# A change to a kernel

A Trainium2 kernel in raw Bass. Each change is traced through the code before it is run; then its result is given, and at the end why.

## The inputs

The reference program's inputs, by name, type and shape:

~~~text
x: float32 [4, 256, 256]
ctx_1024: float32 [4, 256, 128]
g_xattn: float32 [1]
g_ffn: float32 [1]
L0_xattn_Wq: float32 [128, 128]
L0_xattn_bq: float32 [128]
L0_xattn_Wk: float32 [128, 128]
L0_xattn_bk: float32 [128]
L0_ffn_gate_w: float32 [64, 256]
L0_ffn_mask_up_w: float32 [8, 256, 8]
L0_ffn_gate_proj_w: float32 [8, 176, 256]
L0_ffn_up_proj_w: float32 [8, 176, 256]
L0_ffn_down_proj_w: float32 [8, 256, 176]
L0_ffn_inv_map: int32 [8, 8]
~~~

## The kernel

This version passes the check below. Parts that the changes do not touch are left out, as marked.

~~~python
from contextlib import ExitStack
import numpy as np
import concourse.bass as bass
from concourse import mybir
ALU = mybir.AluOpType
ACT = mybir.ActivationFunctionType
AX = mybir.AxisListType
F32 = mybir.dt.float32
F16 = mybir.dt.float16
I32 = mybir.dt.int32
P = 128
B, L, D = 4, 256, 256
C = 128
E, G, GS, INNER = 64, 8, 8, 176
T = B * L // P
TB = L // P
KD = D // P
CH = 512
NCH = B * L // CH
TC = CH // P
BC = CH // L
GI = G * INNER
NJ = GI // P
SG = 5
# ... lines 25 to 31 stand in the diff
def mu_segments():
    out = []
# ... lines 34 to 40 left out
K_ID, K_NEG, K_IOTA, K_END = 0, P, P + 1, P + 2
def constants():
    c = np.zeros((P, K_END), np.float32)
    c[:, K_ID:K_ID + P] = np.eye(P)
# ... lines 45 to 56 stand in the diff
        def sem(name):
            return ctx.enter_context(nc.semaphore(name))
        ctx_sb = sb("ctx_sb", [P, B * L])
        wqk_sb, bqk_sb = sb("wqk_sb", [P, 2, C]), sb("bqk_sb", [P, 2])
        gates_sb, tg = sb("gates_sb", [P, 2]), sb("tg", [P, 2])
        cst = sb("cst", [P, K_END])
        x_sb = sb("x_sb", [P, T, D])
# ... lines 64 to 68 left out
        down_hl = sb("down_hl", [P, NJ, 2, D], F16)
# ... lines 70 to 74 left out
        mu_hi = sb("mu_hi", [P, 2, 2, INNER], F16)
        mu = sb("mu", [P, 2, GI], F16)
# ... lines 77 to 94 stand in the diff
        top8 = sb("top8", [P, T, 8])
        weT = sb("weT", [E, B * L])
        fexp, live = score, rest
# ... lines 98 to 135 stand in the diff
        s_wlo = [[sem(f"{name}{piece}_lo_ready") for piece in range(2)] for name in ("gate", "up")]
# ... lines 137 to 143 stand in the diff
        dve_step, pool_step = sem("dve_step"), sem("pool_step")
        SEG = mu_segments()
        DOWN_PIECES = [(n * NJ // 4, (n + 1) * NJ // 4) for n in range(4)]
        MU_BANK = (4, 5)
        WARM_UP = 34
        ident = cst[:, K_ID:K_ID + P]
        neg_mu = cst[:, K_NEG:K_NEG + 1]
        xv = x.rearrange("b (t p) d -> p (b t) d", p=P)
# ... lines 152 to 156 left out
        def _(sp):
            def weights(w, piece):
                name, src = (("gate", gateT), ("up", upT))[w]
# ... lines 160 to 179 stand in the diff
            sp.wait_ge(s_st, 16 * T)
        @block.tensor
        def _(pe):
            def split_mm(dst, lhi, llo, rhi, rlo, start, stop):
                pe.matmul(dst, lhi, rhi, start=start, stop=False)
                pe.matmul(dst, lhi, rlo, start=False, stop=False)
# ... lines 186 to 193 stand in the diff
                    i = pe.matmul(bank[ENERGY[b]][:, t * L:(t + 1) * L], qT[:, m:m + P], kT[:, b * L:(b + 1) * L],
                                  start=True, stop=True)
                i.then_inc(s_e, 1)
            def transpose_batch(b, src, dst_bank, done):
                for k in range(KD):
                    for t in range(TB):
# ... lines 200 to 222 stand in the diff
                pe.wait_ge(s_x2lo, BC * (ch + 1))
# ... lines 224 to 231 left out
            def we_transpose(ch):
                pe.wait_ge(s_we, ch + 1)
                for t in range(TC):
                    i = pe.transpose(bank[ROUTE_T][0:E, t * P:(t + 1) * P], we[:, ch * TC + t, :], ident)
                i.then_inc(s_weT, 1)
            def gather(ch):
# ... lines 238 to 244 left out
                i.then_inc(s_fl, 1)
            def stack_transpose(ch):
# ... lines 247 to 265 stand in the diff
                if n >= 2:
# ... lines 267 to 273 left out
            def tile_x(ch, w, c, par, used):
                if used is not None:
                    pe.wait_ge((s_silu, s_a)[w], used)
# ... lines 277 to 280 left out
            def tile_soft(ch, w, c, s, par):
# ... lines 282 to 295 stand in the diff
            pe.wait_ge(ld["wqk"], 16)
            pe.wait_ge(ld["ctx0"], 16)
            project(0)
            pe.wait_ge(s_kc, 1)
# ... lines 300 to 311 stand in the diff
            pe.wait_ge(s_kc, 2)
            pe.wait_ge(s_qc, 2)
            energy(2)
            energy(3)
            xh2_transpose(0)
            xh2_transpose(1)
            logits(0)
            pe.wait_ge(s_wlo[0][0], KD)
            tile_x(0, 0, 0, 0, None)
            pe.wait_ge(s_wlo[1][0], KD)
            tile_x(0, 1, 0, 0, None)
# ... lines 323 to 367 stand in the diff
                        unit(1, 2 * i + h, s, (NJ + h) % 2, NJ + 2 * i + h - 1)
            unit(1, NJ - 1, 1, (2 * NJ - 1) % 2, 2 * NJ - 2)
            def down_tile(t, h, used):
# ... lines 371 to 382 stand in the diff
            pe.wait_ge(s_ahi, NJ)
            pe.wait_ge(s_alo, NJ)
# ... lines 385 to 389 left out
            pe.wait_ge(s_ahi, NCH * NJ)
            pe.wait_ge(s_alo, NCH * NJ)
# ... lines 392 to 395 left out
        def _(act):
            act.dma_start(ctx_sb[:, 0:CH], ctxT[:, 0:CH]).then_inc(ld["ctx0"], 16)
# ... lines 398 to 404 stand in the diff
                for t in range(b * TB, (b + 1) * TB):
                    act.activation(att[:, t, :], bank[ENERGY[b]][:, (t % TB) * L:(t % TB + 1) * L], ACT.Exp,
                                   bias=rmax[:, t:t + 1], accum_out=rsum[:, t:t + 1]).then_inc(s_exp, 1)
# ... lines 408 to 423 stand in the diff
                    n = ch * TC + t
                    act.activation(score[:, n, :], bank[ROUTE][:, t * E:(t + 1) * E], ACT.Exp,
                                   bias=lmax[:, n:n + 1], accum_out=lsum[:, n:n + 1]).then_inc(s_lexp, 1)
            def weT_copy(ch):
                act.wait_ge(s_weT, ch + 1)
                act.copy(weT[:, ch * CH:(ch + 1) * CH], bank[ROUTE_T][0:E, :]).then_inc(s_weTc, 1)
            def flat_exp(ch):
                act.wait_ge(s_fl, ch + 1)
                act.activation(fexp[:, ch * TC:(ch + 1) * TC, :].rearrange("p t e -> p (t e)"),
# ... lines 433 to 444 stand in the diff
                act.copy(w_hi[w][:, :, cols], w32[w][:, :, cols]).then_inc(s_whi[w], 1)
            def down_hi(n):
                c = slice(*DOWN_PIECES[n])
                act.copy(down_hl[:, c, 0, :], down32[:, c, :]).then_inc(s_dhi, 1)
            def mu_high(n):
# ... lines 450 to 452 left out
                    act.wait_ge(s_mu, n - 1)
# ... lines 454 to 524 stand in the diff
                    n = 2 * i + (NJ + h)
# ... lines 526 to 528 left out
        def _(pool):
            def clear(tile):
                return pool.memset(tile.bitcast(F32) if tile.dtype == F16 else tile, 0.0)
            def reciprocal_root(var, rstd, src, b, batches, ready, done):
                r = slice(b * TB, (b + batches) * TB)
                pool.wait_ge(ready, b + batches)
                step(pool.tensor_scalar(var[:, r], src[:, r, 1], EPS, None, ALU.add))
                pool.tensor_tensor(rstd[:, r], var[:, r], half[:, 0:batches * TB], ALU.pow).then_inc(done, batches)
            steps = [0]
            def step(instruction):
                steps[0] += 1
                instruction.then_inc(pool_step, 1)
                pool.wait_ge(pool_step, steps[0])
            def weight_lo(w, piece, k):
                pool.wait_ge(s_whi[w], piece + 1)
# ... lines 544 to 554 stand in the diff
                    pool.tensor_scalar(att[:, t, :], att[:, t, :], rinv[:, t:t + 1], tg[:, 0:1],
                                       ALU.mult, ALU.mult).then_inc(s_att[b // BC], 1)
            def activation_low(n, c, par, tok):
# ... lines 558 to 570 stand in the diff
            for pad, mask in ((pad_hi, mask_hi), (pad_lo, mask_lo)):
                for s, first in ((0, 0), (1, 1)):
                    for k in range(KD):
                        g0 = BASE[s] + first
                        dst = pad[:, k, s, :].rearrange("p (g w) -> p g w", w=P)[:, first:SG, 0:3 * COPY]
                        dst = dst.rearrange("p g (r c) -> p g r c", r=3)[:, :, :, 0:GS]
# ... lines 577 to 582 stand in the diff
            step(pool.tensor_tensor(inv_f[:, :], inv_f[:, :], inv_n[:, :], ALU.add))
            step(pool.tensor_scalar(inv_f[:, :], inv_f[:, :], 0.0, float(E - 1), ALU.max, ALU.min))
# ... lines 585 to 610 stand in the diff
                                       ALU.subtract).then_inc(s_dlo, 1)
# ... lines 612 to 617 left out
        def _(dve):
            steps = [0]
            def step(instruction):
                steps[0] += 1
                instruction.then_inc(dve_step, 1)
                dve.wait_ge(dve_step, steps[0])
# ... lines 624 to 630 left out
                i.then_inc(done, 1)
# ... lines 632 to 645 stand in the diff
                dve.tensor_reduce(rmax[:, b * TB:(b + 1) * TB],
                                  bank[ENERGY[b]][:, :].rearrange("p (t n) -> p t n", t=TB), AX.X, ALU.max,
                                  negate=True).then_inc(s_rmax, 1)
            def sum_reciprocal(b):
                dve.wait_ge(s_exp, (b + 1) * TB)
                dve.reciprocal(rinv[:, b * TB:(b + 1) * TB], rsum[:, b * TB:(b + 1) * TB]).then_inc(s_rinv, 1)
            def scale_att(b):
                sum_reciprocal(b)
                dve.wait_ge(s_rinv, b + 1)
                for t in range(b * TB, (b + 1) * TB):
# ... lines 656 to 665 stand in the diff
                for t in range(b * TB, (b + 1) * TB):
                    i = dve.tensor_scalar(xh2[:, t, :], x_sb[:, t, :], mv2[:, t, 0:1], rstd2[:, t:t + 1],
                                          ALU.subtract, ALU.mult)
                i.then_inc(s_xh2, 1)
# ... lines 670 to 676 stand in the diff
                dve.tensor_reduce(lmax[:, ch * TC:(ch + 1) * TC],
                                  bank[ROUTE][:, 0:TC * E].rearrange("p (t e) -> p t e", t=TC), AX.X, ALU.max,
                                  negate=True).then_inc(s_lmax, 1)
            def top_scores(ch):
                r, tiles = slice(ch * TC, (ch + 1) * TC), range(ch * TC, (ch + 1) * TC)
                dve.wait_ge(s_lexp, (ch + 1) * TC)
# ... lines 683 to 689 left out
                for t in tiles:
# ... lines 691 to 715 stand in the diff
                    i = dve.tensor_copy(stk[:, r, s, COPY:2 * COPY], src)
# ... lines 717 to 725 stand in the diff
                dve.tensor_tensor(w_lo[w][:, k, cols], w32[w][:, k, cols], w_hi[w][:, k, cols],
                                  ALU.subtract).then_inc(s_wlo[w][piece], 1)
            def mu_stack(n):
                s, slot, a, z = SEG[n]
                dve.wait_ge(s_muhi, n + 1)
                dve.scalar_tensor_tensor(mu[:, :, a:z], mu_hi[:, n % 2, :, 0:z - a], neg_mu,
# ... lines 732 to 810 stand in the diff
           L0_ffn_mask_up_w, L0_ffn_gate_proj_w, L0_ffn_up_proj_w, L0_ffn_down_proj_w, L0_ffn_inv_map):
    import concourse.bacc as bacc
    from concourse.bass_utils import run_bass_kernel_spmd
    inv = np.ascontiguousarray(L0_ffn_inv_map).reshape(-1)
    if inv.dtype.itemsize == 8:
        inv = inv.view(np.int32)[::2]
# ... lines 817 to 822 stand in the diff
        "gateT": np.asarray(L0_ffn_gate_proj_w).reshape(GI, D).T,
        "upT": np.asarray(L0_ffn_up_proj_w).reshape(GI, D).T,
        "downT": np.asarray(L0_ffn_down_proj_w).transpose(0, 2, 1).reshape(GI, D),
        "maskgwT": np.concatenate([np.asarray(L0_ffn_mask_up_w).transpose(1, 0, 2).reshape(D, E),
# ... lines 827 to 833 stand in the diff
    args = [nc.dram_tensor(k, v.shape, mybir.dt.from_np(v.dtype), kind="ExternalInput").ap()
# ... lines 835 to 839 left out
~~~

## The check

Each version is built for the chip and then run in the instruction-level simulator with its race detector on. The run must end, and the outputs must be finite and agree with the reference within bounds. A version can fail by a data race, a semaphore race, a deadlock, NaN or inf, wrong values, a read of memory that it has not written, or a refusal by the build. The simulator fills memory that was never written with NaN and refuses most reads of bytes that still belong to an earlier tile. The race detector takes semaphore waits and drains, with what follows from them, as order. Queue order serves between TensorE's matmuls and transposes, except in the row-tile case below; on another engine it does not order a compute instruction's write after an earlier compute instruction's read, whatever the distance. It also counts as data races, when nothing orders them, two engines on one PSUM bank and 32-partition quadrant, reads included; two matmuls from different row tiles of one tiling mode into one bank and quadrant; and two Pool instructions in which different Q7 cores both read or both write the same 16 partitions, the cores being counted from each operand's start partition. A wait on an engine's compute instruction covers its earlier compute instructions. Most reads of SBUF or PSUM bytes last written under another tensor's name are refused, padding included.

## Change 1, to the kernel above

~~~diff
--- before.py
+++ after.py
@@ -25,7 +25,6 @@
 COPY = SG * GS
 BASE = (0, G - SG)
 SPLIT = 6
-SC_SCALE = 256.0
 EPS = 1e-5
 TINY = 2.0 ** -40
 EDGE = SPLIT * P
@@ -45,12 +44,12 @@
     c[COPY:2 * COPY, K_NEG] = -1.0
     c[:, K_IOTA] = np.arange(P)
     return c
-def indicator():
-    c = np.zeros((2 * G, GI), np.float32)
-    for r in range(2 * G):
-        c[r, r % G * INNER:(r % G + 1) * INNER] = 1.0 / SC_SCALE
-    return c
-def block_kernel(nc, ctxT, x, wqkT, bqk, gates, gateT, upT, downT, maskgwT, inv_map, consts, ind, out):
+def scalar_pieces(c):
+    first, edge = c * P // INNER, (c * P // INNER + 1) * INNER - c * P
+    if edge < P:
+        return (first, 0, edge), (first + 1, edge, P)
+    return (first, 0, P // 2), (first, P // 2, P)
+def block_kernel(nc, ctxT, x, xT, wqkT, bqk, gates, gateT, upT, downT, maskgwT, inv_map, consts, out):
     with ExitStack() as ctx:
         def sb(name, shape, dt=F32):
             return ctx.enter_context(nc.sbuf_tensor(name, shape, dt))
@@ -77,18 +76,17 @@
         inv_i, inv_f, inv_n = sb("inv_i", [E, E], I32), sb("inv_f", [E, E]), sb("inv_n", [E, E])
         onehot = sb("onehot", [E, E])
         id16 = sb("id16", [P, P], F16)
-        ind32, ind16 = sb("ind32", [2 * G, GI]), sb("ind16", [P, GI], F16)
         qT, kT = sb("qT", [P, B * L]), sb("kT", [P, B * L])
-        xh1 = sb("xh1", [P, T, D])
         stats, mv = sb("stats", [P, TC, 6]), sb("mv", [P, T, 2])
         stats2, mv2 = sb("stats2", [P, TC, 6]), sb("mv2", [P, T, 2])
         half = sb("half", [P, TC])
         var1, rstd1 = sb("var1", [P, T]), sb("rstd1", [P, T])
+        mr1, shift1 = sb("mr1", [P, T]), sb("shift1", [P, T])
         var2, rstd2 = sb("var2", [P, T]), sb("rstd2", [P, T])
         rmax, rsum, rinv = sb("rmax", [P, T]), sb("rsum", [P, T]), sb("rinv", [P, T])
         att = sb("att", [P, T, L])
-        xh1T, attT = sb("xh1T", [P, 2, TB, L]), sb("attT", [P, B, TB, L])
-        xh2 = xh1
+        xT_sb, attT = sb("xT_sb", [P, KD, B * L]), sb("attT", [P, B, TB, L])
+        xh2 = sb("xh2", [P, T, D])
         xT_hi, xT_lo = sb("xT_hi", [P, KD, B * L], F16), sb("xT_lo", [P, KD, B * L], F16)
         lmax, lsum, linv = sb("lmax", [P, T]), sb("lsum", [P, T]), sb("linv", [P, T])
         score, rest, we = sb("score", [P, T, E]), sb("rest", [P, T, E]), sb("we", [P, T, E])
@@ -98,38 +96,39 @@
         den, dinv, scal = sb("den", [P, T, G]), sb("dinv", [P, T, G]), sb("scal", [P, T, G])
         soft = sb("soft", [P, T, E])
         stk = sb("stk", [P, T, 2, P], F16)
-        sck = sb("sck", [P, T, 2 * G], F16)
         stkT = sb("stkT", [P, 2, B * L], F16)
-        sckT = sb("sckT", [P, B * L], F16)
+        scalT = sb("scalT", [G, B * L])
+        scal_rows = sb("scal_rows", [P, 2, CH])
         warm, unused = sb("warm", [P, P], F16), sb("unused", [P, 2])
         silu, act32 = sb("silu", [P, 2, CH]), sb("act32", [P, 2, CH])
         a_hi = w_all[:, :].bitcast(F16).rearrange("p (c n) -> p c n", c=NJ)
         a_lo = sb("a_lo", [P, NJ, B * L], F16)
         bank = [ctx.enter_context(nc.psum_tensor(f"bank{i}", [P, 512], F32)) for i in range(8)]
-        QK = (4, 5)
+        QK = ((4, 5), (6, 7))
         ENERGY = (0, 2, 1, 3)
-        XH1T = (1, 3, 1, 3)
-        MIX = (0, 2, 6, 7)
+        MIX = (0, 2, 1, 3)
+        XH2T = (0, 2, 6, 7)
         ROUTE, ROUTE_T = 6, 7
-        GATE, UP, SCAL = (0, 1), (2, 3), (4, 5)
-        ld = {n: sem("ld_" + n) for n in ("ctx0", "ctx1", "wqk", "bqk", "gates", "cst", "ind", "x0", "x1", "mg", "inv",
+        GATE, UP = (0, 1), (2, 3)
+        ld = {n: sem("ld_" + n) for n in ("ctx0", "ctx1", "wqk", "bqk", "gates", "cst", "x0", "x1", "xT0", "xT1", "mg", "inv",
                                            "gate0", "gate1", "up0", "up1", "down")}
         s_mv1, s_mv2, s_rstd2 = sem("mv1_ready"), sem("mv2_ready"), sem("rstd2_ready")
         s_stk0, s_warm = sem("stack_ends_cleared"), sem("warm_cleared")
-        s_zero, s_id16, s_ind16 = sem("zeroed"), sem("id16_ready"), sem("ind16_ready")
+        s_id16 = sem("id16_ready")
+        s_sc, s_scT, s_scTc = sem("scalars_ready"), sem("scalarsT_ready"), sem("scalarsT_copied")
+        s_rows = [sem(f"scalar_rows{par}") for par in range(2)]
         s_tg = sem("gates_tanh")
         s_q, s_k, s_qc, s_kc = sem("q_ready"), sem("k_ready"), sem("q_copied"), sem("k_copied")
         s_rstd1, s_rinv = sem("rstd1_ready"), sem("rinv_ready")
-        s_xh1 = [sem(f"chunk{ch}_xh1_ready") for ch in range(NCH)]
+        s_shift, s_xc = sem("shift1_ready"), sem("x_shifted")
         s_e, s_rmax, s_exp = sem("energy_ready"), sem("rowmax_ready"), sem("exp_ready")
         s_att = [sem(f"chunk{ch}_att_ready") for ch in range(NCH)]
         s_attT, s_attTc = sem("attT_ready"), sem("attT_copied")
-        s_xhT, s_xhTc = sem("xh1T_ready"), sem("xh1T_copied")
         s_xm, s_x1, s_xh2 = sem("xm_ready"), sem("x1_ready"), sem("xh2_ready")
         s_x2T, s_x2hi, s_x2lo = sem("xh2T_ready"), sem("xT_hi_ready"), sem("xT_lo_ready")
         s_lg, s_lmax, s_lexp, s_we = sem("logits_ready"), sem("lmax_ready"), sem("lexp_ready"), sem("we_ready")
         s_weT, s_weTc = sem("weT_ready"), sem("weT_copied")
-        s_fl, s_fexp = sem("flat_ready"), sem("fexp_ready")
+        s_fl, s_fexp, s_dinv = sem("flat_ready"), sem("fexp_ready"), sem("dinv_ready")
         s_stk, s_stT, s_stTc = sem("stack_ready"), sem("stackT_ready"), sem("stackT_copied")
         s_onehot = sem("onehot_ready")
         s_whi = [sem("gate_hi_ready"), sem("up_hi_ready")]
@@ -137,7 +136,7 @@
         s_dhi, s_dlo = sem("down_hi_ready"), sem("down_lo_ready")
         s_mghi, s_mglo, s_pad = sem("mask_gw_hi_ready"), sem("mask_gw_lo_ready"), sem("pad_ready")
         s_mup, s_muhi, s_mu = sem("mu_psum_ready"), sem("mu_hi_ready"), sem("mu_ready")
-        s_g, s_u, s_sc = sem("g_ready"), sem("u_ready"), sem("sc_ready")
+        s_g, s_u = sem("g_ready"), sem("u_ready")
         s_silu, s_a, s_ahi, s_alo = sem("silu_ready"), sem("act_ready"), sem("a_hi_ready"), sem("a_lo_ready")
         s_prod, s_y0 = sem("silu_up_ready"), sem("y0_added")
         s_y, s_out, s_st = sem("y_ready"), sem("out_ready"), sem("stored")
@@ -160,20 +159,32 @@
                 cols = (slice(0, EDGE), slice(EDGE, GI))[piece]
                 sp.dma_start(w32[w][:, :, cols], src.rearrange("(k p) j -> p k j", p=P)[:, :, cols]
                              ).then_inc(ld[f"{name}{piece}"], 16)
+            xTv = xT.rearrange("(k p) n -> p k n", p=P)
             sp.dma_start(wqk_sb[:, :, :], wqkT.rearrange("p (w c) -> p w c", w=2)).then_inc(ld["wqk"], 16)
-            sp.dma_start(x_sb[:, 0:TC, :], xv[:, 0:TC, :]).then_inc(ld["x0"], 16)
             sp.dma_start(gates_sb[:, :], gates.partition_broadcast(P)).then_inc(ld["gates"], 16)
             sp.dma_start(mg32[:, :, :], maskgwT.rearrange("(k p) e -> p k e", p=P)).then_inc(ld["mg"], 16)
-            sp.dma_start(cst[:, :], consts).then_inc(ld["cst"], 16)
+            sp.dma_start(x_sb[:, 0:TC, :], xv[:, 0:TC, :]).then_inc(ld["x0"], 16)
             weights(0, 0)
             sp.dma_start(ctx_sb[:, CH:], ctxT[:, CH:]).then_inc(ld["ctx1"], 16)
+            sp.dma_start(cst[:, :], consts).then_inc(ld["cst"], 16)
+            sp.dma_start(xT_sb[:, :, 0:CH], xTv[:, :, 0:CH]).then_inc(ld["xT0"], 16)
             sp.dma_start(inv_i[:, :], inv_map.partition_broadcast(E)).then_inc(ld["inv"], 16)
             weights(1, 0)
             sp.dma_start(x_sb[:, TC:T, :], xv[:, TC:T, :]).then_inc(ld["x1"], 16)
             weights(0, 1)
             weights(1, 1)
-            sp.dma_start(ind32[:, :], ind).then_inc(ld["ind"], 16)
+            sp.dma_start(xT_sb[:, :, CH:], xTv[:, :, CH:]).then_inc(ld["xT1"], 16)
             sp.dma_start(down32[:, :, :], downT.rearrange("(c p) d -> p c d", p=P)).then_inc(ld["down"], 16)
+            for n in range(NCH * NJ):
+                ch, c = n // NJ, n % NJ
+                if c == 0:
+                    sp.wait_ge(s_scTc, ch + 1)
+                if n >= 2:
+                    sp.wait_ge(s_prod, n - 1)
+                for g, a, z in scalar_pieces(c):
+                    row = scalT[g:g + 1, ch * CH:(ch + 1) * CH].rearrange("g (a n) -> g a n", a=1)
+                    sp.dma_start(scal_rows[a:z, n % 2, :],
+                                 row.to_broadcast([1, z - a, CH])).then_inc(s_rows[n % 2], 16)
             with sp.Fori(0, T) as t:
                 sp.wait_ge(s_out, t + 1)
                 sp.dma_start(ov[:, bass.ds(t, 1), :], x_sb[:, bass.ds(t, 1), :]).then_inc(s_st, 16)
@@ -186,8 +197,8 @@
                 return pe.matmul(dst, llo, rhi, start=False, stop=stop)
             def project(ch):
                 n = slice(ch * CH, (ch + 1) * CH)
-                pe.matmul(bank[QK[1]][:, :], wqk_sb[:, 1, :], ctx_sb[:, n], start=True, stop=True).then_inc(s_k, 1)
-                pe.matmul(bank[QK[0]][:, :], wqk_sb[:, 0, :], ctx_sb[:, n], start=True, stop=True).then_inc(s_q, 1)
+                pe.matmul(bank[QK[ch][1]][:, :], wqk_sb[:, 1, :], ctx_sb[:, n], start=True, stop=True).then_inc(s_k, 1)
+                pe.matmul(bank[QK[ch][0]][:, :], wqk_sb[:, 0, :], ctx_sb[:, n], start=True, stop=True).then_inc(s_q, 1)
             def energy(b):
                 for t in range(TB):
                     m = b * L + t * P
@@ -200,23 +211,22 @@
                         i = pe.transpose(dst_bank[:, k * L + t * P:k * L + (t + 1) * P],
                                          src[:, b * TB + t, k * P:(k + 1) * P], ident)
                 i.then_inc(done, 1)
-            def xh1_transpose(b):
-                pe.wait_ge(s_xh1[b // BC], TB * (b % BC + 1))
-                transpose_batch(b, xh1, bank[XH1T[b]], s_xhT)
             def att_transpose(b):
                 pe.wait_ge(s_att[b // BC], TB * (b % BC + 1))
                 transpose_batch(b, att, bank[ENERGY[b]], s_attT)
             def mix(b):
                 pe.wait_ge(s_attTc, b + 1)
-                pe.wait_ge(s_xhTc, b + 1)
+                if b % BC == 0:
+                    pe.wait_ge(ld[f"xT{b // BC}"], 16)
                 for t in range(TB):
+                    n = b * L + t * P
                     for k in range(KD):
-                        i = pe.matmul(bank[MIX[b]][:, t * L:(t + 1) * L], xh1T[:, b % 2, k, t * P:(t + 1) * P],
+                        i = pe.matmul(bank[MIX[b]][:, t * L:(t + 1) * L], xT_sb[:, k, n:n + P],
                                       attT[:, b, k, :], start=(k == 0), stop=(k == KD - 1))
                 i.then_inc(s_xm, 1)
             def xh2_transpose(b):
                 pe.wait_ge(s_xh2, b + 1)
-                transpose_batch(b, xh2, bank[MIX[b]], s_x2T)
+                transpose_batch(b, xh2, bank[XH2T[b]], s_x2T)
             def logits(ch):
                 if ch == 0:
                     pe.wait_ge(s_mglo, 1)
@@ -247,19 +257,23 @@
                 if ch == 0:
                     pe.wait_ge(s_id16, 1)
                 pe.wait_ge(s_stk, ch + 1)
-                dst, dst_sc = bank[ROUTE_T][:, :].bitcast(F16), bank[ROUTE][:, :].bitcast(F16)
+                dst = bank[ROUTE_T][:, :].bitcast(F16)
                 for t in range(TC):
                     for s in range(2):
-                        pe.transpose(dst[:, s * CH + t * P:s * CH + (t + 1) * P], stk[:, ch * TC + t, s, :],
-                                     id16[:, :])
-                    i = pe.transpose(dst_sc[0:2 * G, t * P:(t + 1) * P], sck[:, ch * TC + t, :], id16[:, :])
+                        i = pe.transpose(dst[:, s * CH + t * P:s * CH + (t + 1) * P], stk[:, ch * TC + t, s, :],
+                                         id16[:, :])
                 i.then_inc(s_stT, 1)
+            def scalar_transpose(ch):
+                pe.wait_ge(s_sc, ch + 1)
+                for t in range(TC):
+                    i = pe.transpose(bank[ROUTE][0:G, t * P:(t + 1) * P], scal[:, ch * TC + t, :], ident)
+                i.then_inc(s_scT, 1)
             def mu_segment(n):
                 s, slot, a, z = SEG[n]
                 if n == 0:
                     pe.wait_ge(s_pad, 2)
-                    pe.wait_ge(s_qc, 2)
-                    pe.wait_ge(s_kc, 2)
+                    pe.wait_ge(s_qc, 1)
+                    pe.wait_ge(s_kc, 1)
                 if n in (0, SG):
                     for w in range(2):
                         pe.wait_ge(s_wlo[w][s], KD)
@@ -282,14 +296,10 @@
                 n, col = slice(ch * CH, (ch + 1) * CH), bass.ds(c * P, P)
                 pe.matmul(bank[(GATE, UP)[w][par]][:, :], mu[:, w, col], stkT[:, s, n],
                           start=False, stop=True).then_inc((s_g, s_u)[w], 1)
-            def tile_scalar(ch, c, par):
-                n, col = slice(ch * CH, (ch + 1) * CH), bass.ds(c * P, P)
-                pe.matmul(bank[SCAL[par]][:, :], ind16[:, col], sckT[:, n], start=True, stop=True).then_inc(s_sc, 1)
             def unit(ch, c, s, par, used):
                 for w in range(2):
                     tile_x(ch, w, c, par, used)
                     tile_soft(ch, w, c, s, par)
-                tile_scalar(ch, c, par)
             pe.wait_ge(s_warm, 1)
             for _ in range(WARM_UP):
                 pe.matmul(bank[7][:, 0:P], warm[:, :], warm[:, :], start=True, stop=True)
@@ -300,12 +310,10 @@
             pe.wait_ge(s_qc, 1)
             energy(0)
             energy(1)
-            pe.wait_ge(ld["cst"], 16)
-            xh1_transpose(0)
             pe.wait_ge(ld["ctx1"], 16)
             project(1)
+            pe.wait_ge(ld["cst"], 16)
             att_transpose(0)
-            xh1_transpose(1)
             att_transpose(1)
             mix(0)
             mix(1)
@@ -323,45 +331,48 @@
             mu_segment(0)
             mu_segment(1)
             we_transpose(0)
-            pe.wait_ge(s_exp, 3 * TB)
-            xh1_transpose(2)
+            att_transpose(2)
+            att_transpose(3)
+            gather(0)
             mu_segment(2)
-            gather(0)
-            pe.wait_ge(s_exp, 4 * TB)
-            xh1_transpose(3)
             mu_segment(3)
+            mix(2)
             mu_segment(4)
-            pe.wait_ge(s_xhTc, 3)
-            att_transpose(2)
-            pe.wait_ge(s_xhTc, 4)
-            att_transpose(3)
+            scalar_transpose(0)
+            mix(3)
             mu_segment(5)
-            pe.wait_ge(s_attTc, 3)
-            tile_x(0, 0, 1, 1, None)
-            pe.wait_ge(s_attTc, 4)
-            tile_x(0, 1, 1, 1, None)
+            stack_transpose(0)
             mu_segment(6)
-            stack_transpose(0)
             mu_segment(7)
             mu_segment(8)
-            pe.wait_ge(s_ind16, 1)
+            pe.wait_ge(s_stTc, 1)
+            tile_soft(0, 0, 0, 0, 0)
+            tile_soft(0, 1, 0, 0, 0)
+            pe.wait_ge(s_x1, 3)
+            tile_x(0, 0, 1, 1, None)
             pe.wait_ge(s_mu, len(SEG))
-            pe.wait_ge(s_stTc, 2)
-            for c in range(2):
-                for w in range(2):
-                    tile_soft(0, w, c, 0, c)
-                tile_scalar(0, c, c)
+            tile_soft(0, 0, 1, 0, 1)
+            pe.wait_ge(s_x1, 4)
+            tile_x(0, 1, 1, 1, None)
+            tile_soft(0, 1, 1, 0, 1)
             for c in range(1, NJ):
                 if c >= 2:
                     unit(0, c, int(c >= SPLIT), c % 2, c - 1)
-                if c in (1, 4):
-                    for b in (2, 3):
-                        (mix if c == 1 else xh2_transpose)(b)
-                elif c in (5, 7, 8):
-                    (logits, we_transpose, gather)[(5, 7, 8).index(c)](1)
-                elif c == 10:
+                if c == 1:
+                    pe.wait_ge(s_scTc, 1)
+                    xh2_transpose(2)
+                    xh2_transpose(3)
+                elif c == 2:
+                    logits(1)
+                elif c == 5:
+                    we_transpose(1)
+                elif c == 6:
+                    gather(1)
+                elif c == 8:
+                    scalar_transpose(1)
+                elif c == 9:
                     stack_transpose(1)
-            pe.wait_ge(s_stTc, 4)
+            pe.wait_ge(s_stTc, 2)
             for s, first, last in ((0, 0, SPLIT // 2), (1, SPLIT // 2, NJ // 2)):
                 with pe.Fori(first, last) as i:
                     for h in range(2):
@@ -371,12 +382,9 @@
                 if used is not None:
                     pe.wait_ge(s_out, used)
                 tok = bass.ds(t * P, P)
-                dst = bank[6 + h]
                 for c in range(NJ):
-                    pe.matmul(dst[:, :], a_hi[:, c, tok], down_hl[:, c, :, :].rearrange("p a d -> p (a d)"),
-                              start=(c == 0), stop=False)
-                    y = pe.matmul(dst[:, 0:D], a_lo[:, c, tok], down_hl[:, c, 0, :],
-                                  start=False, stop=(c == NJ - 1))
+                    y = split_mm(bank[6 + h][:, 0:D], a_hi[:, c, tok], a_lo[:, c, tok],
+                                 down_hl[:, c, 0, :], down_hl[:, c, 1, :], c == 0, c == NJ - 1)
                 y.then_inc(s_y, 1)
             pe.wait_ge(s_dhi, len(DOWN_PIECES))
             pe.wait_ge(s_dlo, len(DOWN_PIECES))
@@ -398,7 +406,7 @@
             act.dma_start(bqk_sb[:, :], bqk).then_inc(ld["bqk"], 16)
             def q_copy(ch):
                 act.wait_ge(s_q, ch + 1)
-                act.activation(qT[:, ch * CH:(ch + 1) * CH], bank[QK[0]][:, :], ACT.Identity,
+                act.activation(qT[:, ch * CH:(ch + 1) * CH], bank[QK[ch][0]][:, :], ACT.Identity,
                                bias=bqk_sb[:, 0:1]).then_inc(s_qc, 1)
             def exps(b):
                 act.wait_ge(s_rmax, b + 1)
@@ -408,16 +416,16 @@
             def attT_copy(b):
                 act.wait_ge(s_attT, b + 1)
                 act.copy(attT[:, b, :, :].rearrange("p k m -> p (k m)"), bank[ENERGY[b]][:, :]).then_inc(s_attTc, 1)
-            def xh1T_copy(b):
-                act.wait_ge(s_xhT, b + 1)
-                if b >= 2:
-                    act.wait_ge(s_xm, b - 1)
-                act.copy(xh1T[:, b % 2, :, :].rearrange("p k n -> p (k n)"), bank[XH1T[b]][:, :]
-                         ).then_inc(s_xhTc, 1)
+            def shift_x(b):
+                if b % BC == 0:
+                    act.wait_ge(s_shift, b // BC + 1)
+                for t in range(b * TB, (b + 1) * TB):
+                    i = act.activation(x_sb[:, t, :], x_sb[:, t, :], ACT.Identity, bias=shift1[:, t:t + 1])
+                i.then_inc(s_xc, 1)
             def x2_hi(b):
                 act.wait_ge(s_x2T, b + 1)
                 act.copy(xT_hi[:, :, b * L:(b + 1) * L],
-                         bank[MIX[b]][:, :].rearrange("p (k n) -> p k n", k=KD)).then_inc(s_x2hi, 1)
+                         bank[XH2T[b]][:, :].rearrange("p (k n) -> p k n", k=KD)).then_inc(s_x2hi, 1)
             def logit_exps(ch):
                 act.wait_ge(s_lmax, ch + 1)
                 for t in range(TC):
@@ -433,12 +441,11 @@
                                bank[ROUTE][:, 0:TC * E], ACT.Exp).then_inc(s_fexp, 1)
             def stack_copy(ch):
                 act.wait_ge(s_stT, ch + 1)
-                n = slice(ch * CH, (ch + 1) * CH)
-                act.copy(stkT[:, :, n], bank[ROUTE_T][:, :].bitcast(F16).rearrange("p (s n) -> p s n", s=2)
-                         ).then_inc(s_stTc, 1)
-                if ch == 0:
-                    act.wait_ge(s_zero, 1)
-                act.copy(sckT[0:2 * G, n], bank[ROUTE][:, :].bitcast(F16)[0:2 * G, 0:CH]).then_inc(s_stTc, 1)
+                act.copy(stkT[:, :, ch * CH:(ch + 1) * CH],
+                         bank[ROUTE_T][:, :].bitcast(F16).rearrange("p (s n) -> p s n", s=2)).then_inc(s_stTc, 1)
+            def scalar_copy(ch):
+                act.wait_ge(s_scT, ch + 1)
+                act.copy(scalT[:, ch * CH:(ch + 1) * CH], bank[ROUTE][0:G, :]).then_inc(s_scTc, 1)
             def weight_hi(w, piece):
                 act.wait_ge(ld[f"{('gate', 'up')[w]}{piece}"], 16)
                 cols = (slice(0, EDGE), slice(EDGE, GI))[piece]
@@ -454,71 +461,80 @@
                 act.copy(mu_hi[:, n % 2, :, 0:z - a],
                          bank[MU_BANK[n % 2]][:, 0:2 * INNER].rearrange("p (w j) -> p w j", w=2)[:, :, 0:z - a]
                          ).then_inc(s_muhi, 1)
-            def activate(n, c, par, tok, used):
+            def gate_silu(n, par, used):
                 act.wait_ge(s_g, n + 1)
                 if used is not None:
                     act.wait_ge(s_a, used)
                 act.activation(silu[:, par, :], bank[GATE[par]][:, :], ACT.Silu).then_inc(s_silu, 1)
+            def activation_high(n, c, par, tok):
                 act.wait_ge(s_a, n + 1)
                 act.copy(a_hi[:, c, tok], act32[:, par, :]).then_inc(s_ahi, 1)
+            def activate(n, c, par, tok, used):
+                gate_silu(n, par, used)
+                activation_high(n, c, par, tok)
             act.wait_ge(s_warm, 1)
             act.activation(unused[:, :], warm[:, 0:2], ACT.Tanh)
-            act.wait_ge(ld["bqk"], 16)
-            q_copy(0)
             act.wait_ge(ld["gates"], 16)
             act.activation(tg[:, :], gates_sb[:, :], ACT.Tanh).then_inc(s_tg, 1)
             act.wait_ge(ld["mg"], 16)
             act.copy(mg_hi[:, :, :], mg32[:, :, :]).then_inc(s_mghi, 1)
+            act.wait_ge(ld["bqk"], 16)
+            q_copy(0)
+            weight_hi(0, 0)
             exps(0)
             exps(1)
-            xh1T_copy(0)
             attT_copy(0)
-            xh1T_copy(1)
             attT_copy(1)
-            weight_hi(0, 0)
             q_copy(1)
+            shift_x(0)
             weight_hi(1, 0)
+            shift_x(1)
             weight_hi(0, 1)
+            weight_hi(1, 1)
             x2_hi(0)
+            exps(2)
             x2_hi(1)
-            exps(2)
-            weight_hi(1, 1)
-            logit_exps(0)
             exps(3)
             act.wait_ge(ld["cst"], 16)
             act.copy(id16[:, :], ident).then_inc(s_id16, 1)
+            logit_exps(0)
             mu_high(0)
             mu_high(1)
             weT_copy(0)
-            xh1T_copy(2)
-            mu_high(2)
-            flat_exp(0)
-            xh1T_copy(3)
-            act.wait_ge(ld["ind"], 16)
-            act.wait_ge(s_zero, 2)
-            act.copy(ind16[0:2 * G, :], ind32[:, :]).then_inc(s_ind16, 1)
-            mu_high(3)
-            mu_high(4)
             attT_copy(2)
             attT_copy(3)
+            flat_exp(0)
+            mu_high(2)
+            mu_high(3)
+            shift_x(2)
+            mu_high(4)
+            scalar_copy(0)
+            shift_x(3)
             mu_high(5)
+            stack_copy(0)
             mu_high(6)
-            stack_copy(0)
             mu_high(7)
             mu_high(8)
             for c in range(NJ):
-                activate(c, c, c % 2, slice(0, CH), c - 1 if c >= 2 else None)
-                if c == 4:
-                    for b in (2, 3):
-                        x2_hi(b)
-                elif c in (5, 7, 8):
-                    (logit_exps, weT_copy, flat_exp)[(5, 7, 8).index(c)](1)
+                gate_silu(c, c % 2, c - 1 if c >= 2 else None)
+                if c == 1:
+                    x2_hi(2)
+                    x2_hi(3)
+                elif c == 3:
+                    logit_exps(1)
+                elif c == 5:
+                    weT_copy(1)
+                elif c == 7:
+                    flat_exp(1)
+                elif c == 9:
+                    scalar_copy(1)
                 elif c == 10:
                     stack_copy(1)
-                if c < len(DOWN_PIECES):
+                activation_high(c, c, c % 2, slice(0, CH))
+                if c % 2 == 0 and c // 2 < len(DOWN_PIECES):
                     if c == 0:
                         act.wait_ge(ld["down"], 16)
-                    down_hi(c)
+                    down_hi(c // 2)
             tok1 = slice(CH, 2 * CH)
             with act.Fori(0, NJ // 2) as i:
                 for h in range(2):
@@ -544,11 +560,15 @@
                 cols = (slice(0, EDGE), slice(EDGE, GI))[piece]
                 pool.tensor_tensor(w_lo[w][:, k, cols], w32[w][:, k, cols], w_hi[w][:, k, cols],
                                    ALU.subtract).then_inc(s_wlo[w][piece], 1)
-            def normalise1(b):
-                pool.wait_ge(s_rstd1, b + 1)
-                for t in range(b * TB, (b + 1) * TB):
-                    pool.tensor_scalar(xh1[:, t, :], x_sb[:, t, :], mv[:, t, 0:1], rstd1[:, t:t + 1],
-                                       ALU.subtract, ALU.mult).then_inc(s_xh1[b // BC], 1)
+            def shifts(ch):
+                r = slice(ch * TC, (ch + 1) * TC)
+                reciprocal_root(var1, rstd1, mv, ch * BC, BC, s_mv1, s_rstd1)
+                pool.wait_ge(s_rstd1, BC * (ch + 1))
+                step(pool.tensor_tensor(mr1[:, r], rstd1[:, r], mv[:, r, 0], ALU.mult))
+                if ch == 0:
+                    pool.wait_ge(s_tg, 1)
+                pool.tensor_scalar(shift1[:, r], mr1[:, r], tg[:, 0:1], -1.0, ALU.mult, ALU.mult
+                                   ).then_inc(s_shift, 1)
             def scale_att(b):
                 pool.wait_ge(s_rinv, b + 1)
                 for t in range(b * TB, (b + 1) * TB):
@@ -558,13 +578,10 @@
                 pool.wait_ge(s_ahi, n + 1)
                 pool.tensor_tensor(a_lo[:, c, tok], act32[:, par, :], a_hi[:, c, tok],
                                    ALU.subtract).then_inc(s_alo, 1)
-            clear(sckT[:, :]).then_inc(s_zero, 1)
             step(pool.memset(half[:, :], -0.5))
             clear(pad_hi[:, :, :, :].rearrange("p k s w -> p (k s w)"))
             step(clear(pad_lo[:, :, :, :].rearrange("p k s w -> p (k s w)")))
             pool.memset(stk[:, :, :, 3 * COPY:], 0.0).then_inc(s_stk0, 1)
-            reciprocal_root(var1, rstd1, mv, 0, 1, s_mv1, s_rstd1)
-            reciprocal_root(var1, rstd1, mv, 1, 1, s_mv1, s_rstd1)
             pool.wait_ge(s_mghi, 1)
             pool.tensor_tensor(mg_lo[:, :, :], mg32[:, :, :], mg_hi[:, :, :], ALU.subtract).then_inc(s_mglo, 1)
             pool.wait_ge(s_mglo, 1)
@@ -577,6 +594,7 @@
                         src = mask[:, k, g0 * GS:(g0 + SG - first) * GS].rearrange("p (g a i) -> p g a i", a=1, i=GS)
                         i = pool.tensor_copy(dst, src.to_broadcast([P, SG - first, 3, GS]))
                 i.then_inc(s_pad, 1)
+            shifts(0)
             pool.wait_ge(ld["inv"], 16)
             step(pool.tensor_copy(inv_f[:, :], inv_i[:, :]))
             step(pool.tensor_scalar(inv_n[:, :], inv_f[:, :], 0.0, float(E), ALU.is_lt, ALU.mult))
@@ -585,26 +603,23 @@
             pool.wait_ge(ld["cst"], 16)
             pool.tensor_scalar(onehot[:, :], inv_f[:, :], cst[0:E, K_IOTA:K_IOTA + 1], None,
                                ALU.is_equal).then_inc(s_onehot, 1)
-            weight_lo(0, 0, 0)
             reciprocal_root(var2, rstd2, mv2, 0, 1, s_mv2, s_rstd2)
             reciprocal_root(var2, rstd2, mv2, 1, 1, s_mv2, s_rstd2)
-            weight_lo(0, 0, 1)
-            reciprocal_root(var1, rstd1, mv, 2, 2, s_mv1, s_rstd1)
+            weight_lo(1, 0, 0)
+            weight_lo(1, 0, 1)
+            scale_att(2)
+            scale_att(3)
             weight_lo(0, 1, 0)
             weight_lo(0, 1, 1)
-            normalise1(2)
             weight_lo(1, 1, 0)
             weight_lo(1, 1, 1)
-            normalise1(3)
-            scale_att(2)
-            scale_att(3)
-            clear(ind16[:, :]).then_inc(s_zero, 1)
+            shifts(1)
             for c in range(NJ):
-                if c in (2, 3):
-                    reciprocal_root(var2, rstd2, mv2, c, 1, s_mv2, s_rstd2)
+                if c == 0:
+                    reciprocal_root(var2, rstd2, mv2, 2, 2, s_mv2, s_rstd2)
                 activation_low(c, c, c % 2, slice(0, CH))
-                if 4 <= c < 4 + len(DOWN_PIECES):
-                    n = c - 4
+                if c % 2 and c // 2 < len(DOWN_PIECES):
+                    n = c // 2
                     pool.wait_ge(s_dhi, n + 1)
                     d = slice(*DOWN_PIECES[n])
                     pool.tensor_tensor(down_hl[:, d, 1, :], down32[:, d, :], down_hl[:, d, 0, :],
@@ -632,14 +647,9 @@
             def statistics1(b):
                 dve.wait_ge(ld[f"x{b // BC}"], 16)
                 statistics(mv, stats, b, s_mv1)
-            def normalise1(b):
-                dve.wait_ge(s_rstd1, b + 1)
-                for t in range(b * TB, (b + 1) * TB):
-                    dve.tensor_scalar(xh1[:, t, :], x_sb[:, t, :], mv[:, t, 0:1], rstd1[:, t:t + 1],
-                                      ALU.subtract, ALU.mult).then_inc(s_xh1[b // BC], 1)
             def k_copy(ch):
                 dve.wait_ge(s_k, ch + 1)
-                dve.tensor_scalar(kT[:, ch * CH:(ch + 1) * CH], bank[QK[1]][:, :], bqk_sb[:, 1:2], None,
+                dve.tensor_scalar(kT[:, ch * CH:(ch + 1) * CH], bank[QK[ch][1]][:, :], bqk_sb[:, 1:2], None,
                                   ALU.add).then_inc(s_kc, 1)
             def row_max(b):
                 dve.wait_ge(s_e, b + 1)
@@ -656,10 +666,16 @@
                     dve.tensor_scalar(att[:, t, :], att[:, t, :], rinv[:, t:t + 1], tg[:, 0:1],
                                       ALU.mult, ALU.mult).then_inc(s_att[b // BC], 1)
             def residual(b):
-                r = slice(b * TB, (b + 1) * TB)
+                if b % BC == 0:
+                    dve.wait_ge(s_rstd1, b + BC)
+                dve.wait_ge(s_xc, b + 1)
                 dve.wait_ge(s_xm, b + 1)
-                step(dve.tensor_tensor(x_sb[:, r, :].rearrange("p t d -> p (t d)"), bank[MIX[b]][:, :],
-                                       x_sb[:, r, :].rearrange("p t d -> p (t d)"), ALU.add))
+                for t in range(b * TB, (b + 1) * TB):
+                    i = dve.scalar_tensor_tensor(x_sb[:, t, :], bank[MIX[b]][:, (t % TB) * L:(t % TB + 1) * L],
+                                                 rstd1[:, t:t + 1], x_sb[:, t, :], ALU.mult, ALU.add)
+                i.then_inc(s_x1, 1)
+            def statistics2(b):
+                dve.wait_ge(s_x1, b + 1)
                 statistics(mv2, stats2, b, s_mv2)
             def normalise2(b):
                 dve.wait_ge(s_rstd2, b + 1)
@@ -670,7 +686,7 @@
             def x2_lo(b):
                 dve.wait_ge(s_x2hi, b + 1)
                 dve.tensor_tensor(xT_lo[:, :, b * L:(b + 1) * L],
-                                  bank[MIX[b]][:, :].rearrange("p (k n) -> p k n", k=KD),
+                                  bank[XH2T[b]][:, :].rearrange("p (k n) -> p k n", k=KD),
                                   xT_hi[:, :, b * L:(b + 1) * L], ALU.subtract).then_inc(s_x2lo, 1)
             def logit_max(ch):
                 dve.wait_ge(s_lg, ch + 1)
@@ -691,25 +707,28 @@
                     i = dve.match_replace(rest[:, t, :], top8[:, t, :], score[:, t, :], 0.0)
                 step(i)
                 dve.tensor_tensor(we[:, r, :], score[:, r, :], rest[:, r, :], ALU.subtract).then_inc(s_we, 1)
+            def grouped(tile, r):
+                return tile[:, r, :].rearrange("p t (g i) -> p (t g) i", i=GS)
             def slot_softmax(ch):
                 r = slice(ch * TC, (ch + 1) * TC)
                 flat = bank[ROUTE][:, 0:TC * E]
-                def grouped(tile):
-                    return tile[:, r, :].rearrange("p t (g i) -> p (t g) i", i=GS)
                 def flattened(tile):
                     return tile[:, r, :].rearrange("p t e -> p (t e)")
                 dve.wait_ge(s_fexp, ch + 1)
                 step(dve.tensor_scalar(flattened(live), flat, 0.0, TINY, ALU.not_equal, ALU.max))
-                dve.tensor_reduce(flattened(scal), flat.rearrange("p (g i) -> p g i", i=GS), AX.X, ALU.add)
+                dve.tensor_reduce(flattened(scal), flat.rearrange("p (g i) -> p g i", i=GS), AX.X, ALU.add
+                                  ).then_inc(s_sc, 1)
                 step(dve.tensor_tensor(fexp[:, r, :], fexp[:, r, :], live[:, r, :], ALU.mult))
-                step(dve.tensor_reduce(flattened(den), grouped(fexp), AX.X, ALU.add))
-                step(dve.reciprocal(dinv[:, r, :], den[:, r, :]))
-                step(dve.tensor_tensor(grouped(soft), grouped(fexp),
+                step(dve.tensor_reduce(flattened(den), grouped(fexp, r), AX.X, ALU.add))
+                dve.reciprocal(dinv[:, r, :], den[:, r, :]).then_inc(s_dinv, 1)
+            def make_stacks(ch):
+                r = slice(ch * TC, (ch + 1) * TC)
+                dve.wait_ge(s_dinv, ch + 1)
+                step(dve.tensor_tensor(grouped(soft, r), grouped(fexp, r),
                                        dinv[:, r, :].rearrange("p t (g a) -> p (t g) a", a=1)
                                        .to_broadcast([P, TC * G, GS]), ALU.mult))
                 if ch == 0:
                     dve.wait_ge(s_stk0, 1)
-                dve.tensor_scalar(sck[:, r, 0:G], scal[:, r, :], SC_SCALE, None, ALU.mult)
                 for s in range(2):
                     src = soft[:, r, BASE[s] * GS:BASE[s] * GS + COPY]
                     dve.tensor_copy(stk[:, r, s, 0:COPY], src)
@@ -717,9 +736,9 @@
                 step(i)
                 for s in range(2):
                     src = soft[:, r, BASE[s] * GS:BASE[s] * GS + COPY]
-                    dve.tensor_tensor(stk[:, r, s, 2 * COPY:3 * COPY], src, stk[:, r, s, 0:COPY], ALU.subtract)
-                dve.scalar_tensor_tensor(sck[:, r, G:2 * G], scal[:, r, :], SC_SCALE, sck[:, r, 0:G],
-                                         ALU.mult, ALU.subtract).then_inc(s_stk, 1)
+                    i = dve.tensor_tensor(stk[:, r, s, 2 * COPY:3 * COPY], src, stk[:, r, s, 0:COPY],
+                                          ALU.subtract)
+                i.then_inc(s_stk, 1)
             def weight_lo(w, piece, k):
                 dve.wait_ge(s_whi[w], piece + 1)
                 cols = (slice(0, EDGE), slice(EDGE, GI))[piece]
@@ -732,79 +751,86 @@
                                          bank[MU_BANK[n % 2]][:, 0:2 * INNER]
                                          .rearrange("p (w j) -> p w j", w=2)[:, :, 0:z - a],
                                          ALU.mult, ALU.add).then_inc(s_mu, 1)
-            def multiply(n, par, low):
+            def multiply(n, par, rows, low):
                 dve.wait_ge(s_silu, n + 1)
-                dve.wait_ge(s_u, n + 1)
-                dve.tensor_tensor(silu[:, par, :], silu[:, par, :], bank[UP[par]][:, :], ALU.mult
+                dve.wait_ge(s_rows[par], 32 * rows)
+                dve.tensor_tensor(silu[:, par, :], silu[:, par, :], scal_rows[:, par, :], ALU.mult
                                   ).then_inc(s_prod, 1)
                 dve.wait_ge(s_prod, n + 1)
-                dve.wait_ge(s_sc, n + 1)
+                dve.wait_ge(s_u, n + 1)
                 if low is not None:
                     dve.wait_ge(s_ahi, low)
                     dve.wait_ge(s_alo, low)
-                dve.tensor_tensor(act32[:, par, :], silu[:, par, :], bank[SCAL[par]][:, :], ALU.mult
+                dve.tensor_tensor(act32[:, par, :], silu[:, par, :], bank[UP[par]][:, :], ALU.mult
                                   ).then_inc(s_a, 1)
             dve.memset(warm[:, :].bitcast(F32), 0.0).then_inc(s_warm, 1)
-            statistics1(0)
             dve.wait_ge(ld["bqk"], 16)
             k_copy(0)
+            statistics1(0)
             statistics1(1)
             row_max(0)
-            normalise1(0)
             row_max(1)
             dve.wait_ge(s_tg, 1)
             scale_att(0)
-            normalise1(1)
             scale_att(1)
             k_copy(1)
-            statistics1(2)
+            weight_lo(0, 0, 0)
+            weight_lo(0, 0, 1)
             residual(0)
+            statistics2(0)
             residual(1)
+            statistics2(1)
             normalise2(0)
-            statistics1(3)
+            row_max(2)
             normalise2(1)
             x2_lo(0)
-            row_max(2)
+            row_max(3)
             x2_lo(1)
-            weight_lo(1, 0, 0)
-            weight_lo(1, 0, 1)
+            sum_reciprocal(2)
+            statistics1(2)
             logit_max(0)
-            row_max(3)
-            sum_reciprocal(2)
+            sum_reciprocal(3)
+            statistics1(3)
             top_scores(0)
-            sum_reciprocal(3)
-            for n in range(4):
-                mu_stack(n)
+            mu_stack(0)
+            mu_stack(1)
+            mu_stack(2)
             slot_softmax(0)
-            for n in range(4, len(SEG)):
-                mu_stack(n)
+            mu_stack(3)
+            residual(2)
+            mu_stack(4)
+            make_stacks(0)
+            mu_stack(5)
+            residual(3)
+            statistics2(2)
+            mu_stack(6)
+            mu_stack(7)
+            statistics2(3)
+            mu_stack(8)
             for c in range(NJ):
-                multiply(c, c % 2, c - 1 if c >= 2 else None)
-                if c in (1, 2):
-                    residual(c + 1)
-                elif c in (3, 4):
+                multiply(c, c % 2, c // 2 + 1, c - 1 if c >= 2 else None)
+                if c in (0, 1):
                     for b in (2, 3):
-                        {3: normalise2, 4: x2_lo}[c](b)
-                elif c == 5:
+                        (normalise2, x2_lo)[c](b)
+                elif c == 2:
                     logit_max(1)
-                elif c == 6:
+                elif c == 3:
                     top_scores(1)
-                elif c == 9:
+                elif c == 7:
                     slot_softmax(1)
+                elif c == 8:
+                    make_stacks(1)
             with dve.Fori(0, NJ // 2) as i:
                 for h in range(2):
                     n = 2 * i + (NJ + h)
-                    multiply(n, (NJ + h) % 2, n - 1)
-            multiply(2 * NJ - 1, (2 * NJ - 1) % 2, 2 * NJ - 2)
+                    multiply(n, (NJ + h) % 2, i + ((NJ + h) // 2 + 1), n - 1)
+            multiply(2 * NJ - 1, (2 * NJ - 1) % 2, NJ, 2 * NJ - 2)
             with dve.Fori(0, T // 2) as i:
                 for h in range(2):
                     t = 2 * i + h
                     row = x_sb[:, bass.ds(t, 1), :].rearrange("p t d -> p (t d)")
                     dve.wait_ge(s_y, t + 1)
                     dve.scalar_tensor_tensor(row, bank[6 + h][:, 0:D], tg[:, 1:2], row,
-                                             ALU.mult, ALU.add).then_inc(s_y0, 1)
-                    dve.wait_ge(s_y0, t + 1)
-                    dve.scalar_tensor_tensor(row, bank[6 + h][:, D:2 * D], tg[:, 1:2], row,
                                              ALU.mult, ALU.add).then_inc(s_out, 1)
 _OUT = ((B, L, D), "float32")
 def kernel(x, ctx_1024, g_xattn, g_ffn, L0_xattn_Wq, L0_xattn_bq, L0_xattn_Wk, L0_xattn_bk, L0_ffn_gate_w,
@@ -817,6 +843,7 @@
     arrays = {
         "ctxT": np.asarray(ctx_1024).reshape(B * L, C).T,
         "x": np.asarray(x),
+        "xT": np.asarray(x).reshape(B * L, D).T,
         "wqkT": np.concatenate([np.asarray(L0_xattn_Wq).T, np.asarray(L0_xattn_Wk).T], 1),
         "bqk": np.stack([np.asarray(L0_xattn_bq), np.asarray(L0_xattn_bk)], 1),
         "gates": np.concatenate([np.asarray(g_xattn), np.asarray(g_ffn)]),
@@ -827,7 +854,6 @@
                                    np.asarray(L0_ffn_gate_w).T], 1),
         "inv_map": inv,
         "consts": constants(),
-        "ind": indicator(),
     }
     arrays = {f"in_{k}": np.ascontiguousarray(v) for k, v in arrays.items()}
     nc = bacc.Bacc("TRN2", target_bir_lowering=False, num_devices=1)
~~~

### Trace

1. The hunks in order.
 - Constants: `SC_SCALE` and `indicator` go. `scalar_pieces` arrives, and `xT` becomes an input.
 - Buffers: ind32, ind16, xh1, xh1T, sck and sckT go. mr1, shift1, xT_sb, a separate xh2, scalT and scal_rows come.
 - Banks: QK becomes ((4,5),(6,7)), MIX (0,2,1,3), XH2T (0,2,6,7). SCAL goes.
 - Semaphores: s_shift, s_xc, s_sc, s_scT, s_scTc, s_rows[2] and s_dinv come.
 - SP: xT loads and a broadcast loop of 22 trips.
 - PE: the mix operand, `scalar_transpose`, a new order, and `split_mm` in the down product.
 - ACT: `shift_x`, `scalar_copy`, split `activate`, a new order.
 - Pool: `shifts(ch)` and a new order.
 - DVE: `residual` scales by rstd1, `make_stacks` is split off, `multiply` reads scal_rows, the tail has one operation.

2. Space. Removed: 5632+2816+4096+256+2048 = 14848 B (xh1's 8192 become xh2's). Added: 8192+4096+4096+64 = 16448 B. Growth is 1600 B. Inferring the left-out weight, mask and pad declarations from their uses gives about 212,600 B, or about 212,740 with 32-byte padding, against about 212,800. It is tight but fits; the declarations in lines 64 to 68 and 70 to 74 are left out, so this is not certain.

3. Does the new algebra hold? Attention rows are scaled by rinv and tg, so each sums to tg. Then sum((x−m)·r·att) = r·(x·attᵀ) − r·m·tg. `shift1` is mr1·tg·(−1), and `residual` computes PSUM·rstd1 + shifted x. xT_sb holds raw x, with columns b·L+t·P matching the tokens of `xv`. The values agree.

4. x_sb is rewritten in place by ACT. Could statistics still be reading it? `shift_x` waits s_shift; `shifts` waits s_mv1 at 2 or 4, raised by DVE after both batches' statistics. `residual` waits `s_xc, b + 1`, s_rstd1 at 2 (b=0) or 4 (b=2), and s_xm. `statistics2` waits s_x1. Every edge is a semaphore.

5. `scalar_pieces`. c=0: edge 176, so (0,0,64),(0,64,128). c=1: edge 48, so (0,0,48),(1,48,128). c=4: (2,0,16),(3,16,128). c=10: first 7, edge 128, so halves of group 7. There are always two pieces covering 128 partitions, and g stays at most 7. The source `scalT[g:g+1]` takes its partition from dim 0 and repeats with step 0. The Trainium skill's DMA page allows a repeating source. Dest [z−a,512] and source [1,z−a,512] have equal counts; no printed line shows whether the builder objects to the unit dimension.

6. Can s_rows be met by a wrong increment? Each tile adds 32 to its parity. Tile n's DMAs follow `s_prod >= n - 1`, so multiply n−2 has finished, and it waited for its parity's full count. No second tile of the same parity is in flight. Multiply counts: n=0 gives 32; n=10 gives 32·6; loop n=11 (i=0,h=0) has rows 6, the sixth odd tile; n=12 has rows 7, the seventh even; n=21 has NJ=11. All agree. The skill's warning about two DMAs sharing a semaphore does not bite, because only the pair's whole total is awaited. The same s_prod wait protects the row buffer from being overwritten early.

7. Early banks. project(1) writes 7 and 6, used before only by PE warm-up on 7. PE waits s_kc 2 and s_qc 2 before logits(0) takes bank 6. Mu segments use 4 and 5, read only by q_copy(0) and k_copy(0), so waits at 1 suffice. mix(b) overwrites ENERGY[b] after s_attTc b+1. xh2_transpose(0) and (1) overwrite 0 and 2 after s_xh2, behind residual. tile_x(0) opens 0 and 2 after logits awaited s_x2lo 2; nothing else touches 0 or 2 until tile_soft, since energies, attention transposes and mixes 2,3 are in 1 and 3.

8. Tile 1 opens bank 1 after `s_x1, 3` and bank 3 after `s_x1, 4`, which cover residual(2) and (3). xh2_transpose(2),(3) write 6 and 7: s_scTc 1 releases 6, s_stTc 1 releases 7. logits(1) follows s_x2lo 4, which is behind x2_hi's reads too.

9. Does scalar_transpose collide with slot_softmax in bank 6? s_sc sits on the tensor_reduce, which comes after the tensor_scalar read, and DVE had awaited s_fexp. No later softmax line reads `flat`. The 8 output partitions equal the 8 that `scalar_copy` reads, so scalT is fully written.

10. tile_soft for c=0 precedes the wait for all nine segments. Is mu ready? c=0 needs columns 0..127, segment 0. Segment 8 comes earlier in PE order, and ACT's mu_high(2) already waits s_mu 1. PE's own wait beneath `if n >= 2:` is left out, but PE awaits s_stTc 1, raised by stack_copy(0) after mu_high(5), which waited s_mu 4. Segment 0 is done.

11. Middle queues. PE: mu0, mu1, weT, attT2, attT3, gather, mu2, mu3, mix2, mu4, scalT, mix3, mu5, stack, mu6..8. ACT's flat_exp(0) precedes mu_high(2), and gather precedes mu2, so DVE's mu_stack(2) proceeds, then slot_softmax(0), mu_stack(3), residual(2). residual(2) needs mix(2), before mu4, and shift_x(2), before mu_high(4). make_stacks(0) needs mu_stack(4), satisfied before ACT's scalar_copy(0). residual(3) needs shift_x(3), before mu_high(5). Pool's shifts(1) needs statistics1(3), issued before top_scores(0). No cycle.

12. Main loop. DVE multiply(0), normalise2(2,3), with Pool's root at c=0 awaiting s_mv2 4; PE transposes at c=1; ACT x2_hi after gate_silu(1); DVE x2_lo after multiply(1); PE logits at c=2, DVE maximum at c=2, ACT exps at c=3 before activation_high(3), DVE top_scores at c=3. multiply(3) needs only a_hi/a_lo count 2. PE we_transpose c=5, gather c=6, ACT flat_exp c=7, DVE softmax c=7, stacks c=8, PE transposes c=8 and 9, ACT copies c=9 and 10. Each consumer's predecessor is behind an already satisfiable tile. SP's n=11 wait on s_scTc 2 is met at c=9.

13. silu[par]: gate_silu waits s_a n−1, after multiply n−2's second operation. act32: `low` n−1 covers both readers. UP and GATE reuse wait s_a and s_silu. a_hi over w_all: PE's s_wlo waits for all pieces precede s_g. down_hi runs at c=0,2,4,6 and its low part at c=1,3,5,7 after s_dhi n+1; four each. `split_mm` gives the same three products in columns 0:D, and s_out guards bank reuse.

14. Weighing. Nothing found fails on a schedule. The residual risks are the SBUF margin and the DMA's shape form. The riskiest new access is the scal_rows rewrite under `multiply`; `sp.wait_ge(s_prod, n - 1)` with `dve.wait_ge(s_rows[par], 32 * rows)` closes it. The forecast is a pass.

Verdict before the run: it passes the check (chance of passing: 82 in 100).

### Result

The version passed the check.

## Why change 1 passed

A near version failed with a data race:

~~~text
RaceCondition: Single-core race (core 0)
READ(up_lo) without proper synchronization with prior op WRITE(up_lo) which is Pool instruction #32, but this READ is only synchronized with Pool instructions through #31.
Prior Instruction I-1587 :  PL TensorTensor wait:S[up_hi_ready]>=1 out=[dt.float16@up_lo_set:[[2816, 128], [1, 768]]] in=[dt.float32@w_all_set+2816:[[5632, 128], [1, 768]], dt.float16@up_hi_set:[[2816, 128], [1, 768]]] op=AluOpType.subtract  update:S[up0_lo_ready]++1
[cut]
~~~

From that version to this one:

~~~diff
--- before.py
+++ after.py
@@ -325,5 +325,7 @@
             xh2_transpose(1)
             logits(0)
+            pe.wait_ge(s_wlo[0][0], KD)
             tile_x(0, 0, 0, 0, None)
+            pe.wait_ge(s_wlo[1][0], KD)
             tile_x(0, 1, 0, 0, None)
             mu_segment(0)
~~~

The easiest place to break is the early gate and up product. `tile_x(0, 1, 0, 0, None)` runs after `logits(0)` and the first gate tile, but change 1 moved the up low part for piece 0 to Pool as `weight_lo(1, 0, 0)` and `weight_lo(1, 0, 1)`, and the gate part to DVE. The line that keeps it right is `pe.wait_ge(s_wlo[1][0], KD)`, with KD = 2, one increment per half.

The near version lacks that wait and its gate twin. Its message names the Pool subtract that writes up_lo and updates `up0_lo_ready`, Pool #32, while the read is synchronized only through #31. That read is likely the first up tile; the body of `tile_x` is left out. #31 is likely the second `reciprocal_root(var2, ...)`, which PE reaches through `s_rstd2` and `s_xh2`.

The gate read was likely covered even there: its subtracts precede `x2_lo(1)` on DVE, and `logits(0)` waits `s_x2lo` at 2. The check's text says a wait on an engine's compute instruction covers its earlier compute instructions. `mu_segment(0)` also waits for both, but comes too late for these reads. The deciding rule, from the check and the message, is that a PE read needs a wait covering the other engine's write.

On a chip. No chip run of this version is shown, and a pass in the simulator leaves that open.

The trace in hindsight. The forecast was right, but no step closed the risk the near run shows. Step 7 followed only the banks of the early tiles, and step 13 named the `s_wlo` waits only for a_hi over w_all.

Step 6 is false in "multiply n−2 has finished": `s_prod` at n−1 proves only its first product, which is the one that reads scal_rows.

Step 12 is false in "multiply(3) needs only a_hi/a_lo count 2": it also waits `s_silu` 4, `s_rows[1]` 64, `s_prod` 4 and `s_u` 4.

Steps 2, 10 and 13 leaned on left-out lines. The result settles, for this check, the space margin of step 2 and the broadcast's shape in step 5.

To carry over. When a change moves the producers of a split weight between engines, find the first TensorE read of each piece and check that a wait before it covers the new producer; a later `mu_segment` wait does not cover an earlier tile.
